# A change to a kernel

A Trainium2 kernel in raw Bass. Each change is traced through the code before it is run; then its result is given, and at the end why.

## The inputs

From the reference program:

~~~python
kernel_name = 'mk_dlrm_tower_d1_rec_r8_170c80'
~~~

The reference program's inputs, by name, type and shape:

~~~text
r_dense_t: float32 [512, 256]
ids: int32 [512, 26]
tbl_0: float32 [1250, 64]
tbl_1: float32 [12500, 64]
tbl_2: float32 [125000, 64]
tbl_3: float32 [12500, 64]
tbl_4: float32 [1250, 64]
tbl_5: float32 [1000, 64]
tbl_6: float32 [12500, 64]
tbl_7: float32 [1250, 64]
tbl_8: float32 [12500, 64]
tbl_9: float32 [125000, 64]
tbl_10: float32 [1000, 64]
tbl_11: float32 [1000, 64]
tbl_12: float32 [1250, 64]
tbl_13: float32 [12500, 64]
tbl_14: float32 [12500, 64]
tbl_15: float32 [12500, 64]
tbl_16: float32 [12500, 64]
tbl_17: float32 [1000, 64]
tbl_18: float32 [1000, 64]
tbl_19: float32 [1250, 64]
tbl_20: float32 [1000, 64]
tbl_21: float32 [125000, 64]
tbl_22: float32 [1000, 64]
tbl_23: float32 [1250, 64]
tbl_24: float32 [1000, 64]
tbl_25: float32 [1000, 64]
W_top1: float32 [768, 512]
b_top1: float32 [512]
W_top2: float32 [512, 256]
b_top2: float32 [256]
W_top3: float32 [256, 1]
L0_rec_Wd: float32 [128, 256]
L0_rec_gd: float32 [128]
L0_rec_bd: float32 [128]
L0_rec_Ws: float32 [128, 64]
L0_rec_gs: float32 [128]
L0_rec_bs: float32 [128]
L0_rec_Wsi: float32 [32, 26]
L0_rec_gsi: float32 [32]
L0_rec_bsi: float32 [32]
L0_rec_Wl: float32 [512, 528]
L0_rec_gl: float32 [512]
L0_rec_bl: float32 [512]
~~~

## The kernel

This version passes the check below. Parts that the changes do not touch are left out, as marked.

~~~python
from contextlib import ExitStack
import concourse.bass as bass
from concourse import mybir
F32 = mybir.dt.float32
I32 = mybir.dt.int32
ALU = mybir.AluOpType
ACT = mybir.ActivationFunctionType
AX = mybir.AxisListType.X
P = 128
BATCH, NSP, DSP = 512, 26, 64
E, PROJ = 128, 32
FLIN, FOUT = 512, 384
DENSE, H1, H2 = 256, 512, 256
EPS = 1e-5
BLOCKS, BU, HS, US = 4, 4, 64, 16
UNITS = BLOCKS * BU
BS = 2 * HS
SLOTS = HS * NSP // P
ALL_SLOTS = BLOCKS * SLOTS
NEW = ((0, 4), (4, 7), (7, 10), (10, 13))
SPAN = 6
KD, KZ, K1, K2 = DENSE // P, FOUT // P, H1 // P, H2 // P
COLS = PROJ + 1
CW = 5
# ... lines 25 to 28 left out
EXTRA = PROJ
LAST = BLOCKS - 1
LINEAR = BU + 2
FIRST_IDS = 2 * NEW[0][1]
NA = PROJ + 2
GQ = 8
# ... lines 35 to 39 left out
def pieces(j):
    out = []
    for c in range(SLOTS):
        lo = max(US * j, first_sample(c))
        hi = min(US * j + US - 1, (P * c + P - 1) // NSP)
# ... lines 45 to 47 left out
def tower(nc, table, ids, small, rows, bs_rows, dense, wl, w1, w2, out):
    with ExitStack() as ctx:
# ... lines 50 to 58 left out
        (wd_f, ws_sb, eye_sb, wsi_f, mask_f, sel_sb, one_i, one_j, at_x, g_i, g_j, b_i, b_j, one_row, cols_sb) = (
            small_sb[:, lo:hi] for lo, hi in zip(SMALL[:-1], SMALL[1:]))
        wd_sb = wd_f.rearrange("p (k e) -> p k e", k=KD)
        b1_c = cols_sb[:, 0:K1]
        b2_c = cols_sb[:, K1:K1 + K2]
        w3_c = cols_sb[:, K1 + K2:K1 + 2 * K2]
# ... lines 65 to 78 left out
        wsi_c = sb("wsi_c", [P, SLOTS, PROJ])
        wsi_x = sb("wsi_x", [P, SLOTS, SPAN, PROJ])
        wsum = sb("wsum", [1, PROJ])
        bias = sb("bias", [P, PROJ])
        B = sb("B", [P, 2, US * PROJ])
        dense_sb = sb("dense_sb", [P, KD, BATCH])
# ... lines 85 to 89 left out
        w1_sb = sb("w1_sb", [P, KZ + KD, H1])
        w1_g = sb("w1_g", [P, KZ, H1])
        b1_z = sb("b1_z", [P, K1])
        w2_sb = sb("w2_sb", [P, K1, H2])
        xstat = sb("xstat", [P, 4, 6])
# ... lines 95 to 105 left out
        U = sb("U", [P, 2, US * PROJ])
        sqB = sb("sqB", [P, 2, US * PROJ])
        ssB = sb("ssB", [P, 2, US])
        sdB = sb("sdB", [P, 2, US])
        rB = sb("rB", [P, 2, US])
        T = sb("T", [P, 2, 2, US, 2 + PROJ])
        Zs = sb("Zs", [PROJ, 2, 7 * CW, BS])
        Zt = sb("Zt", [P, BLOCKS, CW, BS])
# ... lines 114 to 117 left out
        zn = sb("zn", [P, FOUT])
        zT = sb("zT", [P, FOUT])
        hd = sb("hd", [P, K1, BATCH])
        h1T = sb("h1T", [P, K1 * BS])
        h2T = sb("h2T", [P, K2 * BS])
        y_sb = sb("y_sb", [1, BATCH])
# ... lines 124 to 131 stand in the diff
            sem(n) for n in ("d_ids", "d_more", "d_small", "d_rows", "d_bs", "d_dense", "d_wl", "d_w1d", "d_w1",
                             "d_w2", "d_out"))
        gathered = [sem(f"gathered{n}") for n in range(ALL_SLOTS)]
        ids_added, more_added = sem("ids_added"), sem("more_added")
        eps_ready, fills = sem("eps_ready"), sem("fills")
        w_prep = sem("w_prep")
# ... lines 138 to 140 left out
        bias_done, bias_kept, B_added = sem("bias_done"), sem("bias_kept"), sem("B_added")
        x_mul, x_stat, x_sd, x_tr, x_col, xT_ready, x1_done, x1_ready = (
            sem(n) for n in ("x_mul", "x_stat", "x_sd", "x_tr", "x_col", "xT_ready", "x1_done", "x1_ready"))
        am_ready, wl_scaled, m_done, m_kept = sem("am_ready"), sem("wl_scaled"), sem("m_done"), sem("m_kept")
        bz_done, bz_ready, w1_ready = sem("bz_done"), sem("bz_ready"), sem("w1_ready")
        hd_done, hd_ready = sem("hd_done"), sem("hd_ready")
# ... lines 147 to 151 left out
        x_in, Z_done, Z_kept = sem("x_in"), sem("Z_done"), sem("Z_kept")
        d_zt = [sem(f"d_zt{b}") for b in range(BLOCKS)]
        d_zt_act, d_zt_pool = sem("d_zt_act"), sem("d_zt_pool")
        W_done, W_stat, W_mv, W_sd, W_recip, z_normed, z_tr, zT_ready = (
            sem(n) for n in ("W_done", "W_stat", "W_mv", "W_sd", "W_recip", "z_normed", "z_tr", "zT_ready"))
        h1_done, h1_ready, h2_done, h2_ready, y_done, y_copied = (
            sem(n) for n in ("h1_done", "h1_ready", "h2_done", "h2_ready", "y_done", "y_copied"))
        zn_k, turned_k, zT_k = ([sem(f"{n}{k}") for k in range(KZ)] for n in ("zn_k", "turned_k", "zT_k"))
        h1_f, h1T_f = ([sem(f"{n}{f}") for f in range(K1)] for n in ("h1_f", "h1T_f"))
        h2_f, h2T_f = ([sem(f"{n}{f}") for f in range(K2)] for n in ("h2_f", "h2T_f"))
        def z_places(u, gq):
            b, lo = u // BU, 2 * US * (u % BU) + GQ * gq
            return (Zs[:, b % 2, 0:COLS, lo:lo + GQ].rearrange("p c s -> p s c"),
                    psZ[gq * PROJ:(gq + 1) * PROJ, 0:GQ * COLS].rearrange("p (s c) -> p s c", s=GQ))
        def relay(queue, b, q, lo, hi, landed):
            queue.dma_start(Zt[BASE[q]:BASE[q] + ROWS[q], b, :, lo:hi],
                            Zs[FIRST[q] - 1:PROJ, b % 2, CW * q:CW * (q + 1), lo:hi]).then_inc(landed, 16)
        block = ctx.enter_context(nc.Block())
        @block.sync
        def _(sp):
            sp.dma_start(ids_sb[:, :, 0:FIRST_IDS], ids[:, :, 0:FIRST_IDS]).then_inc(d_ids, 16)
            sp.dma_start(ids_sb[:, :, FIRST_IDS:], ids[:, :, FIRST_IDS:]).then_inc(d_more, 16)
            sp.dma_start(small_sb[:, :], small).then_inc(d_small, 16)
            sp.dma_start(w1_sb[:, KZ:, :], w1[:, KZ:, :]).then_inc(d_w1d, 16)
            sp.wait_ge(gathered[3], 32)
            sp.dma_start(wl_sb[:, :, :], wl).then_inc(d_wl, 16)
            sp.wait_ge(gathered[7], 32)
            sp.dma_start(w1_sb[:, 0:KZ, :], w1[:, 0:KZ, :]).then_inc(d_w1, 16)
            sp.wait_ge(gathered[11], 32)
            sp.dma_start(w2_sb[:, :, :], w2).then_inc(d_w2, 16)
            for b in range(BLOCKS - 1):
                sp.wait_ge(Z_kept, 4 * BU * (b + 1))
                if b == 0:
# ... lines 185 to 196 stand in the diff
        @block.gpsimd
        def _(pool):
            pool.wait_ge(d_ids, 16)
            pool.tensor_tensor(row_id[:, 0:FIRST_IDS], ids_sb[:, 0, 0:FIRST_IDS], ids_sb[:, 1, 0:FIRST_IDS],
                               ALU.add).then_inc(ids_added, 1)
            pool.wait_ge(ids_added, 1)
            for k in range(ALL_SLOTS):
                if 2 * k == FIRST_IDS:
                    pool.wait_ge(more_added, 1)
                for h in range(2):
                    pool.indirect_dma_start(
                        g_sb[:, k, h * DSP:(h + 1) * DSP], None, table,
                        bass.IndirectOffsetOnAxis(row_id[:, 2 * k + h:2 * k + h + 1], 0),
# ... lines 210 to 216 stand in the diff
                b, (lo, hi) = u // BU, NEW[u % BU]
                if u:
                    pe.wait_ge(sT_ready, u)
                for n, c in enumerate(range(lo, hi)):
                    pe.wait_ge(gathered[SLOTS * b + c], 32)
                    mm = pe.transpose(psT[:, n * P:(n + 1) * P], g_sb[:, SLOTS * b + c, :], eye_sb)
                mm.then_inc(tr_done, 1)
            def norms(u):
                lo, hi = NEW[u % BU]
                pe.wait_ge(sT_ready, u + 1)
                if u == 0:
                    pe.wait_ge(gram_ready, 2)
                else:
                    pe.wait_ge(A_mul, u)
                for n in range(hi - lo):
                    mm = pe.matmul(psG[:, n * P:(n + 1) * P], sT[:, u % 2, n * P:(n + 1) * P], gram[:, :],
                                   start=True, stop=True)
                mm.then_inc(G_done, 1)
            def mix(u):
                b, j = u // BU, u % BU
                pe.wait_ge(s_scaled, u + 1)
                if u == 0:
                    pe.wait_ge(wsi_ready, 1)
                    pe.wait_ge(bias_kept, 1)
# ... lines 241 to 243 left out
                for n, (c, lo, hi) in enumerate(ps_):
                    s0 = first_sample(c)
                    mm = pe.matmul(psU[:, (lo - US * j) * PROJ:(hi - US * j) * PROJ], g_sb[:, SLOTS * b + c, :],
                                   wsi_x[:, c, lo - s0:hi - s0, :], start=(n == 0), stop=(n == len(ps_) - 1),
                                   skip_group_check=True)
                mm.then_inc(U_done, 1)
            def project(u):
# ... lines 251 to 257 stand in the diff
                    pe.matmul(psB[h][:, :], ws_g[h * DSP:(h + 1) * DSP, :], U[h * DSP:(h + 1) * DSP, u % 2, :],
                              start=True, stop=True).then_inc(B_done, 1)
            def inner(u):
# ... lines 261 to 268 stand in the diff
                        for gq in quarters:
                            h, s = gq // 2, (gq % 2) * GQ + n
                            mm = pe.matmul(psZ[gq * PROJ:(gq + 1) * PROJ, n * COLS:(n + 1) * COLS],
                                           T[:, u % 2, h, s, 2:2 + PROJ], T[:, u % 2, h, s, 0:COLS],
# ... lines 273 to 317 stand in the diff
                                       h1T[:, k * BS:(k + 1) * BS], start=(k == 0), stop=(k == K1 - 1))
                mm.then_inc(h2_done, 1)
# ... lines 320 to 338 stand in the diff
                        mm = pe.matmul(psF[f][:, 0:BS], w1_g[:, k, f * P:(f + 1) * P], zT[:, k * BS:(k + 1) * BS],
# ... lines 340 to 345 stand in the diff
                        mm = pe.matmul(psO[f][:, 0:BS], w2_sb[:, k, f * P:(f + 1) * P], h1T[:, k * BS:(k + 1) * BS],
                                       start=(k == 0), stop=(k == K1 - 1))
                        if k == K1 - 1:
                            mm.then_inc(h2_f[f], 1)
                for k in range(K2):
                    pe.wait_ge(h2T_f[k], 1)
# ... lines 352 to 364 stand in the diff
                for f in range(K1):
                    for k in range(KZ):
                        mm = pe.matmul(psH[:, f:f + 1], w1_sb[:, k, f * P:(f + 1) * P], bl_c[:, k:k + 1],
                                       start=(k == 0), stop=(k == KZ - 1))
# ... lines 369 to 375 stand in the diff
                                   stop=(jj == CW - 1))
                mm.then_inc(m_done, 1)
            def x_part():
                pe.wait_ge(x_col, 1)
                for s in range(4):
                    mm = pe.transpose(psB[0][:, s * P:(s + 1) * P], xn[:, s, :], eye_sb)
# ... lines 382 to 388 stand in the diff
            pe.transpose(psT[:, 0:P], ws_c[:, :], eye_sb).then_inc(wsT_done, 1)
            pe.wait_ge(d_dense, 16)
            for s in range(4):
                for k in range(KD):
                    mm = pe.matmul(psX[:, s * E:(s + 1) * E], dense_sb[:, k, s * P:(s + 1) * P],
                                   wd_sb[:, k, :], start=(k == 0), stop=(k == KD - 1))
            mm.then_inc(x_mul, 1)
            pe.wait_ge(wsT_ready, 1)
# ... lines 397 to 443 stand in the diff
            def rows_out(u):
                lo, hi = NEW[u % BU]
                act.wait_ge(tr_done, u + 1)
                if u >= 2:
                    act.wait_ge(G_done, u - 1)
                act.activation(sT[:, u % 2, 0:(hi - lo) * P], psT[:, 0:(hi - lo) * P], ACT.Copy).then_inc(sT_ready, 1)
            def deviation_a(u):
                n = 2 * (NEW[u % BU][1] - NEW[u % BU][0])
                act.wait_ge(A_q, u + 1)
                if u:
                    act.wait_ge(A_r, u)
                act.activation(sdA[:, 0:n], qA[:, 0:n], ACT.Sqrt, bias=eps_c[:, :], scale=1.0 / E).then_inc(A_sd, 1)
            def keep_u(u):
                act.wait_ge(U_done, u + 1)
                if u >= 2:
                    act.wait_ge(B_done, 2 * (u - 1))
                act.activation(U[:, u % 2, :], psU[:, :], ACT.Copy).then_inc(U_ready, 1)
            def squares_b(u, h):
                act.wait_ge(B_added, 2 * u + h + 1)
                if u:
                    act.wait_ge(B_summed, 2 * (u - 1) + h + 1)
                act.activation(sqB[:, h, :], B[:, h, :], ACT.Square).then_inc(B_squared, 1)
            def deviation_b(u, h):
                act.wait_ge(B_summed, 2 * u + h + 1)
                if u:
                    act.wait_ge(B_recip, 2 * (u - 1) + h + 1)
                act.activation(sdB[:, h, :], ssB[:, h, :], ACT.Sqrt, bias=eps_c[:, :],
                               scale=1.0 / PROJ).then_inc(B_sd, 1)
            def enter_x(u):
                if u == 0:
                    act.wait_ge(xT_ready, 1)
                    act.wait_ge(fills, 2)
                if u >= 2:
                    act.wait_ge(Z_done, 4 * (u - 1))
                act.activation(T[:, u % 2, :, :, 1:2],
                               xT[:, 2 * US * u:2 * US * (u + 1)].rearrange("p (h s o) -> p h s o", h=2, o=1),
                               ACT.Copy).then_inc(x_in, 1)
            def keep_z(u, gq):
                b, j = u // BU, u % BU
                act.wait_ge(Z_done, 4 * u + gq + 1)
                if j == 0 and gq == 0:
                    if b == 0:
                        act.wait_ge(fills, 4)
                    if b >= 2:
                        act.wait_ge(d_zt[b - 2], 7 * 16)
                to, product = z_places(u, gq)
                act.activation(to, product, ACT.Copy).then_inc(Z_kept, 1)
            def deviation_w(b):
                act.wait_ge(W_mv, b + 1)
                if b:
                    act.wait_ge(W_recip, b)
                act.activation(zsd[:, :], zmv[:, 1:2], ACT.Sqrt, bias=eps_c[:, :]).then_inc(W_sd, 1)
            def keep_zT(b):
                act.wait_ge(z_tr, b + 1)
                if b:
                    act.wait_ge(h1_done, b)
                act.activation(zT[:, :], psH[:, 0:FOUT], ACT.Copy).then_inc(zT_ready, 1)
            def relu1(b):
                act.wait_ge(h1_done, b + 1)
                if b:
                    act.wait_ge(h2_done, b)
                else:
                    act.wait_ge(bz_ready, 1)
                for f in range(K1):
                    last = act.activation(h1T[:, f * BS:(f + 1) * BS], psW[:, f * BS:(f + 1) * BS], ACT.Relu,
                                          bias=b1_z[:, f:f + 1])
                last.then_inc(h1_ready, 1)
            def relu2(b):
                act.wait_ge(h2_done, b + 1)
                if b:
                    act.wait_ge(y_done, b)
                for f in range(K2):
                    last = act.activation(h2T[:, f * BS:(f + 1) * BS], psH[:, f * BS:(f + 1) * BS], ACT.Relu,
                                          bias=b2_c[:, f:f + 1])
                last.then_inc(h2_ready, 1)
            act.dma_start(dense_sb[:, :, :], dense).then_inc(d_dense, 16)
            act.dma_start(rows_sb[:, :], rows.broadcast_to([P, rows.shape[1]])).then_inc(d_rows, 16)
            act.dma_start(bs_sb[:, :], bs_rows).then_inc(d_bs, 16)
            act.wait_ge(eps_ready, 1)
            act.activation(first_root[:, :], eps_c[:, :], ACT.Sqrt)
            act.wait_ge(wsT_done, 1)
            act.activation(wsT[:, :], psT[:, 0:P], ACT.Copy).then_inc(wsT_ready, 1)
            act.wait_ge(wsum_done, 1)
# ... lines 527 to 565 stand in the diff
                    act.activation(Zt[EXTRA:EXTRA + 2, :, 0, :],
                                   psH[EXTRA:EXTRA + 2, :].rearrange("p (b s) -> p b s", b=BLOCKS), ACT.Identity,
                                   bias=one_row[EXTRA:EXTRA + 2, :]).then_inc(x1_ready, 1)
                if t == 2:
# ... lines 570 to 592 stand in the diff
                               bias=b1_z[:, f:f + 1]).then_inc(h1T_f[f], 1)
            act.wait_ge(y_done, LAST)
            act.wait_ge(h2_f[0], 1)
            act.activation(h2T[:, 0:BS], psO[0][:, 0:BS], ACT.Relu, bias=b2_c[:, 0:1]).then_inc(h2T_f[0], 1)
        @block.vector
        def _(dve):
            def mult_a(u):
                b, (lo, hi) = u // BU, NEW[u % BU]
                n = hi - lo
                dve.wait_ge(G_done, u + 1)
                dve.tensor_tensor(prod[:, 0:n * P], psG[:, 0:n * P],
                                  g_sb[:, SLOTS * b + lo:SLOTS * b + hi, :].rearrange("p k d -> p (k d)"),
                                  ALU.mult).then_inc(A_mul, 1)
            def sums_a(u):
                n = NEW[u % BU][1] - NEW[u % BU][0]
                dve.wait_ge(A_mul, u + 1)
                dve.tensor_reduce(qA[:, 0:2 * n], prod[:, 0:n * P].rearrange("p (m d) -> p m d", d=DSP), AX,
                                  ALU.add).then_inc(A_sum, 1)
                dve.wait_ge(A_sum, u + 1)
                dve.tensor_scalar(qA[:, 0:2 * n], qA[:, 0:2 * n], 0.0, None, ALU.max).then_inc(A_q, 1)
            def recip_a(u):
                n = NEW[u % BU][1] - NEW[u % BU][0]
                dve.wait_ge(A_sd, u + 1)
                dve.reciprocal(rA[:, 0:2 * n], sdA[:, 0:2 * n]).then_inc(A_r, 1)
            def scale_a(u):
                b, (lo, hi) = u // BU, NEW[u % BU]
                n = hi - lo
                dve.wait_ge(A_r, u + 1)
                s = g_sb[:, SLOTS * b + lo:SLOTS * b + hi, :].rearrange("p k (h d) -> p (k h) d", h=2)
                dve.tensor_tensor(s, s, rA[:, 0:2 * n].rearrange("p (m o) -> p m o", o=1).broadcast_to([P, 2 * n, DSP]),
                                  ALU.mult).then_inc(s_scaled, 1)
            def add_b(u, h):
                dve.wait_ge(B_done, 2 * u + h + 1)
                if u:
                    dve.wait_ge(T_ready, 2 * (u - 1) + h + 1)
                dve.tensor_tensor(B[:, h, :].rearrange("p (s j) -> p s j", j=PROJ),
                                  psB[h][:, :].rearrange("p (s j) -> p s j", j=PROJ),
                                  bias[:, :].rearrange("p (o j) -> p o j", o=1).broadcast_to([P, US, PROJ]),
                                  ALU.add).then_inc(B_added, 1)
            def sums_b(u, h):
                dve.wait_ge(B_squared, 2 * u + h + 1)
                dve.tensor_reduce(ssB[:, h, :], sqB[:, h, :].rearrange("p (s j) -> p s j", j=PROJ), AX,
                                  ALU.add).then_inc(B_summed, 1)
# ... lines 636 to 638 left out
            def norm_b(u, h):
# ... lines 640 to 642 left out
                dve.tensor_tensor(T[:, u % 2, h, :, 2:], B[:, h, :].rearrange("p (s j) -> p s j", j=PROJ),
                                  rB[:, h, :].rearrange("p (s o) -> p s o", o=1).broadcast_to([P, US, PROJ]),
                                  ALU.mult).then_inc(T_ready, 1)
            def stat_w(b):
                dve.wait_ge(W_done, b + 1)
                dve.bn_stats(zstat[:, :], psW[:, :]).then_inc(W_stat, 1)
                dve.wait_ge(W_stat, b + 1)
                if b:
                    dve.wait_ge(W_sd, b)
                dve.bn_aggr(zmv[:, :], zstat[:, :]).then_inc(W_mv, 1)
            def norm_w(b):
                dve.wait_ge(W_sd, b + 1)
                dve.reciprocal(zr[:, :], zsd[:, :]).then_inc(W_recip, 1)
                dve.wait_ge(W_recip, b + 1)
                if b:
                    dve.wait_ge(z_tr, b)
                dve.tensor_scalar(zn[:, :], psW[:, 0:FOUT], zmv[:, 0:1], zr[:, :], ALU.subtract,
                                  ALU.mult).then_inc(z_normed, 1)
            def last_block():
                stat_w(LAST)
                dve.wait_ge(W_sd, BLOCKS)
                dve.reciprocal(zr[:, :], zsd[:, :]).then_inc(W_recip, 1)
                dve.wait_ge(W_recip, BLOCKS)
                dve.wait_ge(z_tr, LAST)
# ... lines 667 to 678 stand in the diff
                dve.wait_ge(y_done, BLOCKS)
                dve.tensor_copy(y_sb[:, LAST * BS:], psZ[0:1, 0:BS]).then_inc(y_copied, 1)
# ... lines 681 to 687 stand in the diff
            dve.memset(Zs[:, :, COLS:, :], 0.0).then_inc(fills, 1)
            dve.memset(ones2[:, 1:2], 0.0)
            dve.memset(gram[:, :], 0.0)
            dve.memset(Zt[EXTRA:EXTRA + 32, :, :, :], 0.0).then_inc(fills, 1)
            dve.wait_ge(d_more, 16)
            dve.tensor_tensor(row_id[:, FIRST_IDS:], ids_sb[:, 0, FIRST_IDS:], ids_sb[:, 1, FIRST_IDS:],
                              ALU.add).then_inc(more_added, 1)
            dve.wait_ge(d_small, 16)
            dve.tensor_reduce(ws_mean[:, :], ws_sb, AX, ALU.add).then_inc(w_prep, 1)
            dve.wait_ge(w_prep, 1)
            dve.scalar_tensor_tensor(out=ws_c[:, :], in0=ws_mean[:, :].broadcast_to([P, E]), scalar=-1.0 / E,
                                     in1=ws_sb, op0=ALU.mult, op1=ALU.add).then_inc(w_prep, 1)
            wsi = wsi_f.rearrange("p (c j) -> p c j", c=SLOTS)
            dve.tensor_reduce(wsi_sum[:, :], wsi, AX, ALU.add).then_inc(w_prep, 1)
            dve.wait_ge(d_rows, 16)
            dve.wait_ge(w_prep, 3)
            dve.tensor_tensor(ws_g[:, :], ws_c[:, :], gs_b, ALU.mult).then_inc(w_prep, 1)
            dve.scalar_tensor_tensor(
# ... lines 706 to 733 stand in the diff
            dve.wait_ge(x_stat, 3)
            for s in range(4):
                last = dve.tensor_scalar(xn[:, s, :], psX[:, s * E:(s + 1) * E], xmv[:, s, 0:1], xr[:, s:s + 1],
                                         ALU.subtract, ALU.mult)
            last.then_inc(x_stat, 1)
            dve.wait_ge(x_stat, 4)
            dve.tensor_tensor(xn[:, :, :], xn[:, :, :],
                              gd_b.rearrange("p (o e) -> p o e", o=1).broadcast_to([P, 4, E]), ALU.mult).then_inc(x_stat, 1)
# ... lines 742 to 747 stand in the diff
            dve.tensor_scalar(am[:, :, PROJ + 1], b_j, b_i, float(E), ALU.mult, ALU.mult)
            dve.tensor_scalar(gg[:, :], g_j, g_i, None, ALU.mult).then_inc(w_prep, 1)
            dve.wait_ge(w_prep, 6)
            for jj in range(CW):
# ... lines 752 to 778 stand in the diff
                norm_b(t, 1)
                if t == 1:
                    dve.wait_ge(d_wl, 16)
# ... lines 782 to 807 stand in the diff
    import concourse.bacc as bacc
    from concourse.bass_utils import run_bass_kernel_spmd
    x = {k: np.asarray(v) for k, v in inputs.items()}
    tables = [x[f"tbl_{n}"] for n in range(NSP)]
    def chunks(a):
        a = a.reshape(BLOCKS, BU, 2, US, NSP).transpose(0, 2, 1, 3, 4).reshape(BLOCKS, 2, SLOTS, P)
# ... lines 814 to 819 left out
    r = np.arange(SLOTS * P).reshape(SLOTS, P)
    wsi = x["L0_rec_Wsi"].T[r % NSP].transpose(1, 0, 2).reshape(P, SLOTS * PROJ)
    base = np.array([first_sample(c) for c in range(SLOTS)])[:, None]
    mask = (r // NSP - base)[:, :, None] == np.arange(SPAN)
    mask = mask.transpose(1, 0, 2).reshape(P, SLOTS * SPAN).astype(np.float32)
# ... lines 825 to 827 left out
    col_of = np.full((P, CW), COLS + 1, np.int64)
    for q in range(7):
        for n in range(ROWS[q]):
            row_of[BASE[q] + n] = FIRST[q] + n
            col_of[BASE[q] + n] = np.arange(CW * q, CW * (q + 1))
# ... lines 833 to 872 left out
~~~

## The check

Each version is built for the chip and then run in the instruction-level simulator with its race detector on. The run must end, and the outputs must be finite and agree with the reference within bounds. A version can fail by a data race, a semaphore race, a deadlock, NaN or inf, wrong values, a read of memory that it has not written, or a refusal by the build. The simulator fills memory that was never written with NaN and refuses most reads of bytes that still belong to an earlier tile.

## Change 1, to the kernel above

~~~diff
--- before.py
+++ after.py
@@ -124,8 +124,8 @@
         psT, psG, psU, psZ, psW, psH = ps("psT"), ps("psG"), ps("psU"), ps("psZ"), ps("psW"), ps("psH")
         psB = [ps("psB0"), ps("psB1")]
         psX = psB[0]
-        psD = [psW, psH, psZ, psB[1]]
-        psK = [psH, psG, psZ]
+        psD = [psW, psH, psW, psH]
+        psK = [psG, psZ, psG]
         psF = [psB[0], psB[1], psU, psT]
         psO = [psH, psG]
         d_ids, d_more, d_small, d_rows, d_bs, d_dense, d_wl, d_w1d, d_w1, d_w2, d_out = (
@@ -185,12 +185,12 @@
                     sp.wait_ge(fills, 4)
                 for q in range(7):
                     relay(sp, b, q, 0, BS, d_zt[b])
-            sp.wait_ge(Z_kept, 4 * (UNITS - 1))
+            sp.wait_ge(Z_kept, 4 * (UNITS - 2))
             for q in range(7):
-                relay(sp, LAST, q, 0, BS - 2 * US, d_zt[LAST])
+                relay(sp, LAST, q, 0, BS - 4 * US, d_zt[LAST])
             sp.wait_ge(Z_kept, 4 * UNITS)
             for q in (0, 3, 5):
-                relay(sp, LAST, q, BS - 2 * US, BS, d_zt[LAST])
+                relay(sp, LAST, q, BS - 4 * US, BS, d_zt[LAST])
             sp.wait_ge(y_copied, BLOCKS)
             sp.dma_start(out.rearrange("b o -> o b"), y_sb[:, :]).then_inc(d_out, 16)
             sp.wait_ge(d_out, 16)
@@ -210,7 +210,7 @@
                     ).then_inc(gathered[k], 16)
             pool.wait_ge(Z_kept, 4 * UNITS)
             for q in (2, 6):
-                relay(pool, LAST, q, BS - 2 * US, BS, d_zt_pool)
+                relay(pool, LAST, q, BS - 4 * US, BS, d_zt_pool)
         @block.tensor
         def _(pe):
             def transposes(u):
@@ -251,7 +251,6 @@
                 pe.wait_ge(U_ready, u + 1)
                 if u == 0:
                     pe.wait_ge(xT_ready, 1)
-                    pe.wait_ge(hd_ready, 4)
                 else:
                     pe.wait_ge(B_added, 2 * u)
                 for h in range(2):
@@ -261,8 +260,6 @@
                 pe.wait_ge(x_in, u + 1)
                 if u:
                     pe.wait_ge(Z_kept, 4 * u)
-                else:
-                    pe.wait_ge(hd_ready, 3)
                 for quarters in ((0, 1, 2, 3),) if u < UNITS - 1 else ((0, 1), (2, 3)):
                     pe.wait_ge(T_ready, 2 * u + 1 + quarters[-1] // 2)
                     for n in range(GQ):
@@ -273,45 +270,51 @@
                                            start=True, stop=True)
                             if n == GQ - 1:
                                 mm.then_inc(Z_done, 1)
-            def linear(b):
-                pe.wait_ge(d_zt[b], (7 if b < LAST else 10) * 16)
-                if b == LAST:
-                    pe.wait_ge(d_zt_act, 2 * 16)
-                    pe.wait_ge(d_zt_pool, 2 * 16)
-                if b == 0:
-                    pe.wait_ge(x1_ready, 1)
-                    pe.wait_ge(m_kept, 1)
-                else:
-                    pe.wait_ge(h1_ready, b)
-                for jj in range(CW):
+            def linear(b, lo, hi):
+                if lo == 0:
+                    pe.wait_ge(d_zt[b], (7 if b < LAST else 10) * 16)
+                    if b == LAST:
+                        pe.wait_ge(d_zt_act, 2 * 16)
+                        pe.wait_ge(d_zt_pool, 2 * 16)
+                    if b == 0:
+                        pe.wait_ge(x1_ready, 1)
+                        pe.wait_ge(m_kept, 1)
+                    else:
+                        pe.wait_ge(h1_ready, b)
+                for jj in range(lo, hi):
                     mm = pe.matmul(psW[:, :], Zt[0:KL, b, jj, :], wl_g[0:KL, jj, :], start=(jj == 0),
                                    stop=(jj == CW - 1))
-                mm.then_inc(W_done, 1)
+                if hi == CW:
+                    mm.then_inc(W_done, 1)
             def turn(b):
                 pe.wait_ge(z_normed, b + 1)
                 if b:
-                    pe.wait_ge(y_copied, b)
+                    pe.wait_ge(h2_ready, b)
                 else:
                     pe.wait_ge(bz_ready, 1)
                 for k in range(KZ):
                     mm = pe.transpose(psH[:, k * P:(k + 1) * P], zn[:, k * P:(k + 1) * P], eye_sb)
                 mm.then_inc(z_tr, 1)
-            def layer1(b):
-                pe.matmul(psW[:, :], eye_sb, hd[:, :, b * BS:(b + 1) * BS], start=True, stop=False,
-                          skip_group_check=True)
-                pe.wait_ge(zT_ready, b + 1)
-                if b == 0:
-                    pe.wait_ge(w1_ready, 1)
-                for f in range(K1):
+            def layer1(b, lo, hi):
+                if lo == 0:
+                    pe.matmul(psW[:, :], eye_sb, hd[:, :, b * BS:(b + 1) * BS], start=True, stop=False,
+                              skip_group_check=True)
+                    pe.wait_ge(zT_ready, b + 1)
+                    if b == 0:
+                        pe.wait_ge(w1_ready, 1)
+                for f in range(lo, hi):
                     for k in range(KZ):
                         mm = pe.matmul(psW[:, f * BS:(f + 1) * BS], w1_g[:, k, f * P:(f + 1) * P],
                                        zT[:, k * BS:(k + 1) * BS], start=False, stop=(k == KZ - 1),
                                        skip_group_check=True)
-                mm.then_inc(h1_done, 1)
+                if hi == K1:
+                    mm.then_inc(h1_done, 1)
             def layer2(b):
                 pe.wait_ge(h1_ready, b + 1)
                 if b == 0:
                     pe.wait_ge(d_w2, 16)
+                else:
+                    pe.wait_ge(y_copied, b)
                 for f in range(K2):
                     for k in range(K1):
                         mm = pe.matmul(psH[:, f * BS:(f + 1) * BS], w2_sb[:, k, f * P:(f + 1) * P],
@@ -320,19 +323,22 @@
             def output(b):
                 pe.wait_ge(h2_ready, b + 1)
                 for k in range(K2):
-                    mm = pe.matmul(psH[0:1, K2 * BS:(K2 + 1) * BS], w3_c[:, k:k + 1], h2T[:, k * BS:(k + 1) * BS],
+                    mm = pe.matmul(psH[0:1, FOUT:FOUT + BS], w3_c[:, k:k + 1], h2T[:, k * BS:(k + 1) * BS],
                                    start=(k == 0), stop=(k == K2 - 1))
                 mm.then_inc(y_done, 1)
             def last_block():
                 pe.wait_ge(B_added, 2 * UNITS)
                 for f in range(K1):
                     pe.matmul(psF[f][:, 0:BS], eye_sb, hd[:, f, LAST * BS:], start=True, stop=False)
-                linear(LAST)
-                pe.wait_ge(y_copied, LAST)
+                linear(LAST, 0, CW)
+                layer2(LAST - 1)
                 pe.wait_ge(Z_kept, 4 * UNITS)
                 for k in range(KZ):
                     pe.wait_ge(zn_k[k], 1)
+                    if k == 2:
+                        pe.wait_ge(zT_k[0], 1)
                     pe.transpose(psK[k][:, 0:BS], zn[:, k * P:(k + 1) * P], eye_sb).then_inc(turned_k[k], 1)
+                output(LAST - 1)
                 for k in range(KZ):
                     pe.wait_ge(zT_k[k], 1)
                     for f in range(K1):
@@ -340,6 +346,7 @@
                                        start=False, stop=(k == KZ - 1))
                         if k == KZ - 1:
                             mm.then_inc(h1_f[f], 1)
+                pe.wait_ge(y_copied, LAST)
                 for k in range(K1):
                     pe.wait_ge(h1T_f[k], 1)
                     for f in range(K2):
@@ -352,13 +359,15 @@
                     mm = pe.matmul(psZ[0:1, 0:BS], w3_c[:, k:k + 1], h2T[:, k * BS:(k + 1) * BS],
                                    start=(k == 0), stop=(k == K2 - 1))
                 mm.then_inc(y_done, 1)
-            def dense_part():
-                pe.wait_ge(d_w1d, 16)
-                for f in range(K1):
-                    for k in range(KD):
-                        mm = pe.matmul(psD[f][:, :], w1_sb[:, KZ + k, f * P:(f + 1) * P], dense_sb[:, k, :],
-                                       start=(k == 0), stop=(k == KD - 1))
-                    mm.then_inc(hd_done, 1)
+            def dense_part(f):
+                if f == 0:
+                    pe.wait_ge(d_w1d, 16)
+                if f >= 2:
+                    pe.wait_ge(hd_ready, f - 1)
+                for k in range(KD):
+                    mm = pe.matmul(psD[f][:, :], w1_sb[:, KZ + k, f * P:(f + 1) * P], dense_sb[:, k, :],
+                                   start=(k == 0), stop=(k == KD - 1))
+                mm.then_inc(hd_done, 1)
             def bias_part():
                 pe.wait_ge(d_w1, 16)
                 pe.wait_ge(x1_ready, 1)
@@ -369,7 +378,7 @@
                 mm.then_inc(bz_done, 1)
             def shift_part():
                 pe.wait_ge(am_ready, 1)
-                pe.wait_ge(hd_ready, 1)
+                pe.wait_ge(hd_ready, 3)
                 pe.wait_ge(d_wl, 16)
                 for jj in range(CW):
                     mm = pe.matmul(psW[0:NA, :], am[0:KL, jj, :], wl_sb[0:KL, jj, :], start=(jj == 0),
@@ -382,7 +391,7 @@
                 mm.then_inc(x_tr, 1)
             def x_sum():
                 pe.wait_ge(xT_ready, 1)
-                pe.wait_ge(hd_ready, 2)
+                pe.wait_ge(hd_ready, 4)
                 pe.matmul(psH[EXTRA:EXTRA + 2, :], ones2[:, :], xT[:, :], start=True, stop=True).then_inc(x1_done, 1)
             pe.wait_ge(d_small, 16)
             pe.wait_ge(w_prep, 2)
@@ -397,47 +406,57 @@
             pe.matmul(psG[:, 0:P], wsT[:, :], wsT[:, :], start=True, stop=True).then_inc(gram_done, 1)
             pe.wait_ge(w_prep, 5)
             pe.matmul(psU[0:1, 0:PROJ], sel_sb, wsi_c[:, 0, :], start=True, stop=True).then_inc(wsum_done, 1)
-            dense_part()
-            transposes(0)
+            dense_part(0)
+            dense_part(1)
             pe.wait_ge(d_bs, 16)
             pe.wait_ge(wsum_ready, 1)
             pe.matmul(psU[:, 0:PROJ], bs_sb[:, :], wsum[:, :], start=True, stop=True).then_inc(bias_done, 1)
+            transposes(0)
+            norms(0)
             x_part()
-            norms(0)
-            transposes(1)
-            norms(1)
+            dense_part(2)
             def step(t):
+                b, j = (t - LINEAR) // BU, (t - LINEAR) % BU
+                late = 0 <= b < LAST
                 mix(t)
                 if t:
                     inner(t - 1)
                 project(t)
-                if t + 2 < UNITS:
-                    transposes(t + 2)
+                if t + 1 < UNITS:
+                    transposes(t + 1)
+                if late and j == 1:
+                    linear(b, 2, 3)
+                if late and j == 2:
+                    turn(b)
+                if late and j == 3:
+                    layer1(b, 1, 2)
+                if t + 1 < UNITS:
+                    norms(t + 1)
                 if t == 0:
+                    dense_part(3)
+                if t == 1:
                     x_sum()
-                if t == 1:
                     shift_part()
-                if t == 3:
+                if t == 2:
                     bias_part()
-                b, j = (t - LINEAR) // BU, (t - LINEAR) % BU
-                late = 0 <= b < LAST
                 if late and j == 0:
-                    linear(b)
+                    linear(b, 0, 2)
                 if late and j == 1:
-                    turn(b)
+                    linear(b, 3, CW)
+                    if b:
+                        layer2(b - 1)
                 if late and j == 2:
-                    layer2(b)
+                    layer1(b, 0, 1)
                 if late and j == 3:
-                    output(b)
-                if t + 2 < UNITS:
-                    norms(t + 2)
-                if late and j == 1:
-                    layer1(b)
+                    layer1(b, 2, K1)
+                    if b:
+                        output(b - 1)
             for t in range(UNITS):
                 step(t)
             inner(UNITS - 1)
-            layer2(LAST - 1)
-            output(LAST - 1)
+            output(LAST - 2)
+            turn(LAST - 1)
+            layer1(LAST - 1, 0, K1)
             last_block()
         @block.scalar
         def _(act):
@@ -527,39 +546,49 @@
             act.activation(wsum[:, :], psU[0:1, 0:PROJ], ACT.Copy).then_inc(wsum_ready, 1)
             act.wait_ge(x_stat, 2)
             act.activation(xsd[:, :], xmv[:, :, 1], ACT.Sqrt, bias=eps_c[:, :]).then_inc(x_sd, 1)
-            for f in range(K1):
+            def keep_hd(f):
                 act.wait_ge(hd_done, f + 1)
                 act.activation(hd[:, f, :], psD[f][:, :], ACT.Copy).then_inc(hd_ready, 1)
+            keep_hd(0)
+            keep_hd(1)
             rows_out(0)
             act.wait_ge(x_tr, 1)
             act.activation(xT[:, :], psB[0][:, :], ACT.Copy).then_inc(xT_ready, 1)
             deviation_a(0)
-            rows_out(1)
-            deviation_a(1)
+            keep_hd(2)
             def step(t):
                 b, j = (t - LINEAR) // BU, (t - LINEAR) % BU
                 late = 0 <= b < LAST
-                if late and j == 1:
+                keep_u(t)
+                if late and j == 0 and b:
+                    relu1(b - 1)
+                if late and j == 2:
                     deviation_w(b)
-                keep_u(t)
+                    if b:
+                        relu2(b - 1)
+                if t:
+                    keep_z(t - 1, 0)
+                if t and not (late and j in (0, 2)):
+                    keep_z(t - 1, 1)
+                squares_b(t, 0)
+                if t + 1 < UNITS:
+                    rows_out(t + 1)
+                squares_b(t, 1)
                 if late and j == 2:
-                    relu1(b)
-                if late and j == 3:
-                    relu2(b)
+                    keep_zT(b)
+                enter_x(t)
+                if t and late and j in (0, 2):
+                    keep_z(t - 1, 1)
+                deviation_b(t, 0)
                 if t:
-                    for gq in range(3):
-                        keep_z(t - 1, gq)
-                squares_b(t, 0)
-                squares_b(t, 1)
-                if t + 2 < UNITS:
-                    rows_out(t + 2)
-                if late and j == 1:
-                    keep_zT(b)
-                deviation_b(t, 0)
-                deviation_b(t, 1)
+                    keep_z(t - 1, 2)
+                if t + 1 < UNITS:
+                    deviation_a(t + 1)
                 if t:
                     keep_z(t - 1, 3)
-                enter_x(t)
+                deviation_b(t, 1)
+                if t == 0:
+                    keep_hd(3)
                 if t == 1:
                     act.wait_ge(x1_done, 1)
                     act.wait_ge(fills, 4)
@@ -570,23 +599,22 @@
                     act.wait_ge(m_done, 1)
                     act.wait_ge(wl_scaled, 1)
                     act.activation(wl_g[0:NA, 0, :], psW[0:NA, :], ACT.Copy, scale=g_i[0:NA, :]).then_inc(m_kept, 1)
-                if t + 2 < UNITS:
-                    deviation_a(t + 2)
             for t in range(UNITS):
                 step(t)
+            relu2(LAST - 2)
+            deviation_w(LAST - 1)
             keep_z(UNITS - 1, 0)
             keep_z(UNITS - 1, 1)
-            relu1(LAST - 1)
             act.wait_ge(Z_kept, 4 * UNITS)
             for q in (1, 4):
-                relay(act, LAST, q, BS - 2 * US, BS, d_zt_act)
+                relay(act, LAST, q, BS - 4 * US, BS, d_zt_act)
+            keep_zT(LAST - 1)
+            relu1(LAST - 1)
+            deviation_w(LAST)
             relu2(LAST - 1)
-            deviation_w(LAST)
-            act.wait_ge(h1_done, LAST)
             for k in range(KZ):
                 act.wait_ge(turned_k[k], 1)
                 act.activation(zT[:, k * BS:(k + 1) * BS], psK[k][:, 0:BS], ACT.Copy).then_inc(zT_k[k], 1)
-            act.wait_ge(h2_done, LAST)
             for f in (0, 2):
                 act.wait_ge(h1_f[f], 1)
                 act.activation(h1T[:, f * BS:(f + 1) * BS], psF[f][:, 0:BS], ACT.Relu,
@@ -667,12 +695,12 @@
                 for k in range(KZ):
                     dve.tensor_scalar(zn[:, k * P:(k + 1) * P], psW[:, k * P:(k + 1) * P], zmv[:, 0:1], zr[:, :],
                                       ALU.subtract, ALU.mult).then_inc(zn_k[k], 1)
+                copy_y(LAST - 1)
                 dve.wait_ge(h2_done, LAST)
                 for f in (1, 3):
                     dve.wait_ge(h1_f[f], 1)
                     dve.tensor_scalar(h1T[:, f * BS:(f + 1) * BS], psF[f][:, 0:BS], b1_z[:, f:f + 1], 0.0, ALU.add,
                                       ALU.max).then_inc(h1T_f[f], 1)
-                dve.wait_ge(y_done, LAST)
                 dve.wait_ge(h2_f[1], 1)
                 dve.tensor_scalar(h2T[:, BS:2 * BS], psO[1][:, 0:BS], b2_c[:, 1:2], 0.0, ALU.add,
                                   ALU.max).then_inc(h2T_f[1], 1)
@@ -681,7 +709,7 @@
             def copy_y(b):
                 dve.wait_ge(y_done, b + 1)
                 dve.tensor_copy(y_sb[:, b * BS:(b + 1) * BS],
-                                psH[0:1, K2 * BS:(K2 + 1) * BS]).then_inc(y_copied, 1)
+                                psH[0:1, FOUT:FOUT + BS]).then_inc(y_copied, 1)
             dve.memset(eps_c[:, :], EPS).then_inc(eps_ready, 1)
             dve.memset(ones2[:, 0:1], 1.0).then_inc(fills, 1)
             dve.memset(T[:, :, :, :, 0:1], 1.0).then_inc(fills, 1)
@@ -706,28 +734,28 @@
                 out=wsi_c[:, :, :], scalar=-1.0 / PROJ, in1=wsi, op0=ALU.mult, op1=ALU.add,
                 in0=wsi_sum[:, :].rearrange("p (c o) -> p c o", o=1).broadcast_to([P, SLOTS, PROJ]),
             ).then_inc(w_prep, 1)
+            mask = mask_f.rearrange("p (c w) -> p c w", c=SLOTS)
+            def spread(c):
+                return dve.tensor_tensor(
+                    wsi_x[:, c, :, :], wsi_c[:, c:c + 1, :].broadcast_to([P, SPAN, PROJ]),
+                    mask[:, c, :].rearrange("p (w o) -> p w o", o=1).broadcast_to([P, SPAN, PROJ]), ALU.mult)
+            dve.wait_ge(w_prep, 5)
+            for c in range(9):
+                spread(c)
+            dve.wait_ge(x_mul, 1)
+            for s in range(4):
+                last = dve.bn_stats(xstat[:, s, :], psX[:, s * E:(s + 1) * E])
+            last.then_inc(x_stat, 1)
             dve.wait_ge(gram_done, 1)
             for h in range(2):
                 hs = slice(h * DSP, (h + 1) * DSP)
                 dve.tensor_copy(gram[hs, hs], psG[hs, hs]).then_inc(gram_ready, 1)
-            dve.wait_ge(x_mul, 1)
-            for s in range(4):
-                last = dve.bn_stats(xstat[:, s, :], psX[:, s * E:(s + 1) * E])
-            last.then_inc(x_stat, 1)
-            dve.wait_ge(w_prep, 5)
-            mask = mask_f.rearrange("p (c w) -> p c w", c=SLOTS)
-            for c in range(0, 4):
-                last = dve.tensor_tensor(wsi_x[:, c, :, :], wsi_c[:, c:c + 1, :].broadcast_to([P, SPAN, PROJ]),
-                                         mask[:, c, :].rearrange("p (w o) -> p w o", o=1).broadcast_to([P, SPAN, PROJ]),
-                                         ALU.mult)
             dve.wait_ge(x_stat, 1)
             for s in range(4):
                 last = dve.bn_aggr(xmv[:, s, :], xstat[:, s, :])
             last.then_inc(x_stat, 1)
-            for c in range(4, SLOTS):
-                last = dve.tensor_tensor(wsi_x[:, c, :, :], wsi_c[:, c:c + 1, :].broadcast_to([P, SPAN, PROJ]),
-                                         mask[:, c, :].rearrange("p (w o) -> p w o", o=1).broadcast_to([P, SPAN, PROJ]),
-                                         ALU.mult)
+            for c in range(9, SLOTS):
+                last = spread(c)
             last.then_inc(wsi_ready, 1)
             dve.wait_ge(x_sd, 1)
             dve.reciprocal(xr[:, :], xsd[:, :]).then_inc(x_stat, 1)
@@ -742,6 +770,12 @@
             dve.wait_ge(x_stat, 5)
             dve.tensor_tensor(xn[:, :, :], xn[:, :, :],
                               bd_b.rearrange("p (o e) -> p o e", o=1).broadcast_to([P, 4, E]), ALU.add).then_inc(x_col, 1)
+            dve.wait_ge(bias_done, 1)
+            dve.tensor_copy(bias[:, :], psU[:, 0:PROJ]).then_inc(bias_kept, 1)
+            mult_a(0)
+            sums_a(0)
+            recip_a(0)
+            scale_a(0)
             one_j3 = one_j.rearrange("p (c j) -> p c j", c=CW)
             dve.tensor_scalar(dj[:, :, :], one_j3, b_i, None, ALU.mult)
             dve.tensor_scalar(am[:, :, PROJ], at_x, b_i, None, ALU.mult)
@@ -752,27 +786,25 @@
                 last = dve.scalar_tensor_tensor(out=am[:, jj, 0:PROJ], in0=one_i, scalar=b_j[:, jj:jj + 1],
                                                 in1=dj[:, jj, :], op0=ALU.mult, op1=ALU.add)
             last.then_inc(am_ready, 1)
-            dve.wait_ge(bias_done, 1)
-            dve.tensor_copy(bias[:, :], psU[:, 0:PROJ]).then_inc(bias_kept, 1)
-            mult_a(0)
-            sums_a(0)
-            recip_a(0)
-            scale_a(0)
-            mult_a(1)
-            sums_a(1)
             def step(t):
                 b, j = (t - LINEAR) // BU, (t - LINEAR) % BU
                 late = 0 <= b < LAST
+                if late and j == 2:
+                    stat_w(b)
+                    norm_w(b)
+                if t == 3:
+                    dve.wait_ge(bz_done, 1)
+                    dve.tensor_tensor(b1_z[:, :], psH[:, 0:K1], b1_c, ALU.add).then_inc(bz_ready, 1)
+                add_b(t, 0)
+                add_b(t, 1)
+                sums_b(t, 0)
+                if t + 1 < UNITS:
+                    mult_a(t + 1)
+                    sums_a(t + 1)
+                sums_b(t, 1)
                 if t + 1 < UNITS:
                     recip_a(t + 1)
                     scale_a(t + 1)
-                if late and j == 1:
-                    stat_w(b)
-                    norm_w(b)
-                add_b(t, 0)
-                add_b(t, 1)
-                sums_b(t, 0)
-                sums_b(t, 1)
                 recip_b(t, 0)
                 norm_b(t, 0)
                 recip_b(t, 1)
@@ -782,26 +814,22 @@
                     for jj in range(CW):
                         last = dve.tensor_scalar(wl_g[:, jj, :], wl_sb[:, jj, :], gg[:, jj:jj + 1], None, ALU.mult)
                     last.then_inc(wl_scaled, 1)
-                if t == 3:
+                if t == 2:
                     dve.wait_ge(d_w1, 16)
                     for k in range(KZ):
                         last = dve.tensor_scalar(w1_g[:, k, :], w1_sb[:, k, :], gl_c[:, k:k + 1], None, ALU.mult)
                     last.then_inc(w1_ready, 1)
-                if t == 4:
-                    dve.wait_ge(bz_done, 1)
-                    dve.tensor_tensor(b1_z[:, :], psH[:, 0:K1], b1_c, ALU.add).then_inc(bz_ready, 1)
-                if t + 2 < UNITS:
-                    mult_a(t + 2)
-                    sums_a(t + 2)
-                if late and j == 3:
-                    copy_y(b)
+                if late and j == 3 and b:
+                    copy_y(b - 1)
             for t in range(UNITS):
                 step(t)
+            stat_w(LAST - 1)
             for gq in (2, 3):
                 dve.wait_ge(Z_done, 4 * (UNITS - 1) + gq + 1)
                 to, product = z_places(UNITS - 1, gq)
                 dve.tensor_copy(to, product).then_inc(Z_kept, 1)
-            copy_y(LAST - 1)
+            norm_w(LAST - 1)
+            copy_y(LAST - 2)
             last_block()
 def kernel(**inputs):
     import numpy as np
~~~

### Trace

1. The hunks, in order.
- PSUM names: `psD` becomes W, H, W, H; `psK` becomes G, Z, G.
- Sync and pool relays: the last block splits at `BS - 4*US` = 64; the first half waits on `Z_kept` 56.
- `project`, `inner`: the `hd_ready` waits 4 and 3 are dropped.
- `linear`, `layer1`: split into ranges. `turn` waits on `h2_ready`, `layer2` on `y_copied`.
- `output`, `copy_y`: psH columns 256:384 become 384:512.
- Tensor `last_block`: `layer2(2)` and `output(2)` move in; a `zT_k[0]` wait is added; the `y_copied` wait moves.
- `dense_part(f)` per f; `shift_part` waits on `hd_ready` 3, `x_sum` on 4.
- Tensor, scalar and vector prologues, steps and tails are reordered; the look-ahead goes from t+2 to t+1.
- Removed: scalar tail waits on `h1_done` and `h2_done`, vector tail wait on `y_done`.

2. Constants. UNITS = 16, LINEAR = 6, LAST = 3, BS = 128, KZ = 3, K1 = 4. Late steps: t=6..9 are b=0, t=10..13 are b=1, t=14 and 15 are b=2 with j=0, 1.

3. `psD` reuse. `dense_part(2)` waits `hd_ready` 1, which `keep_hd(0)` gives after reading psW; `dense_part(3)` waits 2. `shift_part` (psW) waits 3 and `x_sum` (psH) waits 4, given by `keep_hd(3)` at the end of scalar step 0. psZ and psB[1] are no longer in `psD`, so the two dropped waits guarded nothing that remains.

4. Prologue, a cycle? Tensor: bias matmul, `transposes(0)`, `norms(0)`, `x_part`, `dense_part(2)`. Scalar: `keep_hd(0,1)`, `rows_out(0)`, the xT copy (`x_tr`), `deviation_a(0)`. Vector: gram copy, `x_col`, bias copy, `mult_a(0)`. `gram_ready` 2 comes before `x_col`, `x_col` before `mult_a(0)`, and `x_tr` needs only `x_col`. No cycle. `norms(0)` rewrites psG behind `gram_ready` 2.

5. Step 0. Tensor: `mix(0)`, `project(0)`, `transposes(1)`, `norms(1)`, `dense_part(3)`. Scalar `squares_b(0,0)` needs `B_added` 1, then `rows_out(1)` needs `tr_done` 2. Vector `sums_b(0,0)`, then `mult_a(1)` needs `G_done` 2, which needs `sT_ready` 2 from `rows_out(1)`; that precedes `squares_b(0,1)`. `deviation_a(1)` needs `A_q` 2, given before `sums_b(0,1)`. `deviation_b(0,1)` follows, and vector `recip_a(1)` precedes `recip_b(0,1)`. All met.

6. Steps 1 to 3. The scalar copy of psH at t=1 needs `x1_done` from `x_sum` at t=1. `bias_part` at t=2 waits `x1_ready` before writing psH. `m_kept` at t=2 needs `wl_scaled` from vector t=1. Vector t=3 reads psH after `bz_done`; `turn(0)` waits `bz_ready`.

7. Late steps, psW. `linear(0)` runs 0:2 at t=6, 2:3 and 3:5 at t=7, with `start=(jj == 0)`; nothing else writes psW between, and `W_done` becomes 1. At t=8 vector `stat_w(0)`, scalar `deviation_w(0)` (after `keep_u(8)`, which needs only `mix(8)`), `norm_w(0)`, then `turn(0)` waits `z_normed` 1. `layer1(0,0,1)` overwrites psW after that wait. At t=10 `linear(1,0,2)` waits `h1_ready` 1 from `relu1(0)`, issued right after `keep_u(10)`. `d_zt[2]` at t=14 needs `Z_kept` 48, reached in scalar step 12.

8. Late steps, psH. `layer2(0)` at t=11 follows `h1_ready` 1, so also `keep_zT(0)`. `relu2(0)` at t=12 gives `h2_ready` 1, which `turn(1)` waits for. `keep_zT(1)` reads psH[:, 0:384] at t=12; `output(0)` writes the same bank at t=13, after `layer1(1,0,1)` waited `zT_ready` 2. `copy_y(0)` reads at vector t=13; `layer2(1)` at t=15 waits `y_copied` 1.

9. Tail, who increments `Z_kept`? In the steps only the scalar engine does: `keep_z(t-1, 0..3)` for t=1..15 gives 60. In the tail scalar `keep_z(15,0)`, `keep_z(15,1)` and the vector copies for gq 2, 3 give four more. Can the vector increments arrive before the scalar count reaches 60? They wait `Z_done` 63 and 64, from `inner(15)`, which waits `Z_kept` 60. So 56 and 60 are met by scalar increments alone, and 64 needs all. The relay of columns 0:64 needs units 12 and 13, that is 56. The counts 7+3 = 10, 2 and 2 relays are unchanged.

10. Tail, a cycle? Tensor: `inner(15)`, `output(1)` (`h2_ready` 2 from `relu2(1)`, after `layer2(1)` at t=15), `turn(2)` (`z_normed` 3). Vector: `stat_w(2)` (`W_done` 3 at t=15), two Z copies, `norm_w(2)` (`W_sd` 3). Scalar: `relu2(1)`, `deviation_w(2)`, `keep_z`, wait on 64. `W_sd` 3 precedes the wait on 64, and the vector copies precede `norm_w(2)`. No cycle here.

11. Tail, psH: is `copy_y(1)` kept apart from `turn(2)`? `output(1)` writes psH[0:1, 384:512] and gives `y_done` 2. Vector order is `norm_w(LAST - 1)` (increments `z_normed` to 3), then `copy_y(LAST - 2)`, whose only wait is `dve.wait_ge(y_done, b + 1)` = 2. It reads psH[0:1, 384:512]. `turn(2)` waits `z_normed` 3 and `h2_ready` 2; the old `pe.wait_ge(y_copied, b)` is gone. The increment to 3 therefore releases both the transposes into psH[:, 0:384] and the vector read of psH, with nothing between them. The bytes are disjoint, but psH is a `[P, 512]` fp32 region (`x_sum` fills 512 columns), one 2 KiB bank, and both touch partitions 0-31. The Trainium skill, "PSUM — Partial Sum Buffer", states that two engines on one bank and quadrant at once collide even on disjoint columns, with wrong data for the reader. The scalar `keep_zT(2)` read of psH waits only `z_tr` 3, so it is unordered with `copy_y(1)` as well. The first `y_copied` 2 wait on the tensor engine is in `layer2(2)`, too late for either. This is a bank conflict with no closing line.

12. Rest of the tail. `linear(3)` waits `h1_ready` 3; `layer2(2)` waits `y_copied` 2. psG turns: k=0 follows `norms(15)`'s reader `mult_a(15)` through `zn_k`; k=2 waits `zT_k[0]`. psZ at k=1 follows `Z_kept` 64. `output(2)` waits `h2_ready` 3; psO writes wait `y_copied` 3 and `h1T_f`, which follow `zT_k[2]`.

13. Removed waits. Scalar `relu1(2)` waits `h1_done` 3 before the zT writes; `relu2(2)` waits `h2_done` 3 before the h1T writes; `copy_y(2)` waits `y_done` 3 before the vector h2T write. Each is covered.

14. Weighing. No cycle or ambiguous semaphore count was found, and every byte-level reuse closed on a wait. The fault is step 11: the vector read of psH in `copy_y(1)` is unordered with the transposes of `turn(2)` and the scalar read in `keep_zT(2)`, on every schedule, and one increment starts both sides. The forecast is a data race of the PSUM bank kind; a detector that compares bytes only would let it through.

Verdict before the run: it fails with a data race (chance of passing: 30 in 100).

### Result

The version failed with a data race.

~~~text
PsumBankConflict: PSUM bank conflict (core 0): PE WRITE(psH) and the earlier DVE READ(psH) both use PSUM bank 5, partitions 0-31, and nothing orders them: the earlier instruction is DVE instruction #286 and engine PE is only synchronized with DVE instructions through #285.
Prior Instruction I-2752 : DVE TensorCopy wait:S[y_done]>=2 out=[dt.float32@y_sb_set+128:[[512, 1], [1, 128]]] in=[dt.float32@psH_set+384:[[512, 1], [1, 128]]]  update:S[y_copied]++1
Current Instruction I-1498 :  PE Matmult wait:S[h2_ready]>=2 out=[dt.float32@psH_set:[[512, 128], [1, 128]]] in=[dt.float32@small_sb_set+384:[[1231, 128], [1, 128]], dt.float32@zn_set:[[384, 128], [1, 128]]] start_tensor_calc=True stop_tensor_calc=True is_transpose=True tile_size=(128, 128) tile_position=(0, 0) 
~~~

## Trying a fix

Step 11 found it: DVE instruction #286 is `copy_y(1)`, waiting on `y_done` 2, and PE I-1498 is the first transpose of `turn(2)`, synchronized only through #285, the `norm_w(2)` result. The tail call needs `y_copied` 2; inside `turn` that value would deadlock `turn(1)`.

~~~diff
--- before.py
+++ after.py
@@ -456,4 +456,5 @@
             inner(UNITS - 1)
             output(LAST - 2)
+            pe.wait_ge(y_copied, LAST - 1)
             turn(LAST - 1)
             layer1(LAST - 1, 0, K1)
~~~

`output(1)` is issued before the new wait, and `copy_y(1)` needs only its `y_done` 2 after `norm_w(2)`, so no cycle forms. The psH read ends before `turn(2)` writes, and `z_tr` 3 then orders `keep_zT(2)` too. The later psH, psG and psZ uses also close on printed waits. The remaining risk is a second fault in the tail or in lines left out, which the first stop may have hidden. Chance of passing: 88 in 100.

The patched version passed the check.

The pass confirms that with the wait the detector finds no bank conflict and the run ends. It does not isolate the `keep_zT(2)` ordering, which no message reported; the patched version was not run on a chip. The patch cures the fault. It gives up only the overlap of the `copy_y(1)` read with `turn(2)`. Issuing that copy before `norm_w(2)` is another place to mend.

## Why change 1 failed

The rule that decides the case is from the Trainium skill, "PSUM — Partial Sum Buffer": accesses by two engines to one bank and 32-partition quadrant need ordering, even on disjoint columns. Before the change, `pe.wait_ge(y_copied, b)` in `turn` covered this pair. On a chip the harm comes when the two accesses overlap: the page gives error status 1004 and wrong data for the reader.

The trace in hindsight. Step 11 decided it, naming the reported pair.

False steps:
- Step 7, "`keep_u(8)`, which needs only `mix(8)`": the code also waits on `B_done` 14. The slip has no effect, since `project(6)` gives that count and precedes `mix(8)` on the tensor engine.
- Step 11, `keep_zT(2)` "waits only `z_tr` 3": it also waits on `h1_done` 2, which does not order it with `copy_y(1)`.
- Steps 11 and 14, the increment "releases both", "one increment starts both sides": `z_normed` 3 releases only `turn(2)`; the copy waits on `y_done` 2 and follows in queue order.

Step 11 inferred the 512-column psH with the `ps` definition left out; the message confirms the shared bank. The result settles step 14's doubt: the detector compares bank and quadrant. The `keep_zT(2)` conflict went unreported; in the patched version its `z_tr` 3 comes after the new wait on `y_copied` 2, which closes it.

To carry over. When a wait that guarded a PSUM bank is replaced and the tail is reordered, list every access to that bank and quadrant by each engine, disjoint columns and reads against reads included. Check that some chain of waits orders each pair from two different engines.
